# A change to a kernel

A Trainium2 kernel in raw Bass. Each change is traced through the code before it is run; then its result is given, and at the end why.

## The inputs

From the reference program:

~~~python
kernel_name = 'mk_gnn_preln_d2_gnn_r32_e39a25'
~~~

The reference program's inputs, by name, type and shape:

~~~text
x: float32 [3125, 128]
src: int32 [103125]
dst: int32 [103125]
edge_attr_64: float32 [103125, 64]
L0_gnn_W1: float32 [128, 256]
L0_gnn_a_src1: float32 [256]
L0_gnn_a_dst1: float32 [256]
L0_gnn_b1: float32 [256]
L0_gnn_W2: float32 [256, 128]
L0_gnn_a_src2: float32 [128]
L0_gnn_a_dst2: float32 [128]
L0_gnn_b2: float32 [128]
L1_gnn_W: float32 [128, 128]
L1_gnn_att_src: float32 [128]
L1_gnn_att_dst: float32 [128]
L1_gnn_bias: float32 [128]
L1_gnn_We: float32 [64, 128]
L1_gnn_be: float32 [128]
~~~

## The kernel

This version passes the check below. Parts that the changes do not touch are left out, as marked.

~~~python
from collections import namedtuple
from contextlib import ExitStack
import concourse.bass as bass
from concourse import mybir
def gat_stack_kernel(nc, x, edges, apart, W1, a_src1, a_dst1, b1, W2, a_src2, a_dst2, b2,
                     W3, a_src3, a_dst3, b3, out):
    fp32, bf16 = mybir.dt.float32, mybir.dt.bfloat16
    i32, u8, fp8 = mybir.dt.int32, mybir.dt.uint8, mybir.dt.float8e3
    ALU, ACT, AX = mybir.AluOpType, mybir.ActivationFunctionType, mybir.AxisListType
    MAX_OVER_PARTITIONS = bass.bass_isa.ReduceOp.max
    N, D = x.shape
    E = edges.shape[0]
    H1 = W1.shape[1]
    KH = H1 // 128
    P = 125
    T = N // P
    WQ = 5
    NW = N // WQ
    WC = T * WQ
    WG = NW // P
    TW = P // WQ
    SLOTS = 256
    REAL = SLOTS - WQ
    KC = SLOTS // 128
# ... lines 25 to 31 left out
    CD = CT * P
    CW = CD // WQ
    RING = 8
# ... lines 35 to 37 left out
    EX = EP + T
    U = 10
# ... lines 40 to 43 left out
    MAGIC = 12582912.0
    assert T * P == N and NW * WQ == N and WG * P == NW and EP * P == E and NS * SAMPLE == EP
    assert EX % U == 0 and WC == P
# ... lines 47 to 49 left out
    WMAX = 21
    COLS = 128
    OH = COLS * WMAX * KC
    SCRATCH = 13312
# ... lines 54 to 59 left out
    with ctx:
        def sb(name, shape, dt=fp32):
            return ctx.enter_context(nc.sbuf_tensor(name, shape, dt))
        def sem(name):
            return ctx.enter_context(nc.semaphore(name))
# ... lines 65 to 71 left out
        scratch = sb("scratch", [128, SCRATCH])
        edge_sb = sb("edge_sb", [P, EP, 2], i32)
        gathered = sb("gathered", [P, WG, SLOTS * 2], i32)
        gath4 = gathered[:, :, :].rearrange("p g (e c) -> p g e c", c=2)
        key_lo = sb("key_lo", [128, WG, P, KC], bf16)
        key_col = sb("key_col", [128, WG, P, KC], bf16)
# ... lines 78 to 95 left out
        win_base = sb("win_base", [P, WG])
        start_f = sb("start_f", [P, WG])
        start_i = sb("start_i", [P, WG], i32)
        covered = sb("covered", [P, 2])
# ... lines 100 to 108 left out
        mvc = sb("mvc", [P, CT, 2])
        rstd = sb("rstd", [P, T])
        nbias = sb("nbias", [P, T])
        numbers = sb("numbers", [P, P])
        neghalf = sb("neghalf", [P, T])
        ab = [sb(f"ab{L}", [P, T, 2]) for L in range(3)]
        ext = sb("ext", [P, 2])
        extg = [sb(f"extg{i}", [P, 2]) for i in range(2)]
        ext_all = sb("ext_all", [P, 2])
        wide_ext = [sb(f"wide_ext{i}", [P, 2]) for i in range(2)]
        spread = [sb(f"spread{i}", [P, 2]) for i in range(2)]
        within = sb("within", [P, 3])
        span = sb("span", [P, 3])
        a_neg = sb("a_neg", [P, T])
        a_leak = sb("a_leak", [P, T])
        tau_a = sb("tau_a", [P, 1])
        sigma = [sb(f"sigma{i}", [P, 1]) for i in range(2)]
        tau = [sb(f"tau{i}", [P, 1]) for i in range(2)]
        shift = [sb(f"shift{i}", [P, 1]) for i in range(2)]
        a_unit = [sb(f"a_unit{i}", [P, T]) for i in range(2)]
        b_low = [sb(f"b_low{i}", [P, T]) for i in range(2)]
        b_cut = [sb(f"b_cut{i}", [P, T]) for i in range(2)]
        b_rest = sb("b_rest", [P, T])
        g_row = [sb(f"g_row{i}", [P, T]) for i in range(2)]
        r_src = [sb(f"r_src{i}", [P, T]) for i in range(2)]
        r_neg = [sb(f"r_neg{i}", [P, T]) for i in range(2)]
        e_src = [sb(f"e_src{i}", [P, T]) for i in range(2)]
        back_of = [sb(f"back_of{i}", [P, T]) for i in range(2)]
        e_top = sb("e_top", [P, CT])
        uv = sb("uv", [P, 2, CT])
        back = sb("back", [P, CT])
        kappa = sb("kappa", [P, T])
        rz = sb("rz", [P, CT])
        featT0 = sb("featT0", [D, CT * P])
        ga = [gathered[:, :, :].rearrange("p g e -> p (g e)").bitcast(fp32)[:, i * CD:(i + 1) * CD] for i in range(2)]
        ext_rows = gathered[:, :, :].rearrange("p g e -> p (g e)").bitcast(fp32)[:, 2 * CD:2 * CD + 2 * P]
        sc_b = scratch[:, :].bitcast(bf16)
        win_dst = hA[:, :, :].rearrange("p t f -> p (t f)")[:, 0:NW]
        after_first = scratch[0:P, 0:NW]
        steps = scratch[0:P, NW:NW + NS + 1]
        step_up = scratch[0:P, 704:704 + P]
        below = scratch[0:P, 832:832 + WG * NS].rearrange("p (g k) -> p g k", g=WG)
# ... lines 151 to 156 stand in the diff
                   for i in range(2)]
        g_lo, g_col, g_hi, g_dst, g_win, g_shift = (scratch[0:P, i * EX:(i + 1) * EX] for i in range(6))
        g_at = 6 * EX
        g_iota = scratch[0:P, g_at:g_at + WQ * WC]
        g_plane = scratch[0:P, g_at + 640:g_at + 640 + WQ * WC]
        g_kept = scratch[0:P, g_at + 1280 + U * 3 * P:g_at + 1440 + U * 3 * P].bitcast(fp8)[:, 0:WQ * WC].rearrange(
            "p (t w q) -> p t w q", t=T, w=WQ)
        g_hot = scratch[0:P, g_at + 1280:g_at + 1280 + U * 3 * P].bitcast(bf16).rearrange(
            "p (u k c) -> p u k c", u=U, k=6)
        ring = [scratch[0:P, i * CD:(i + 1) * CD] for i in range(RING + 1)]
        slot = [ring[s % RING if s < T - 1 else RING] for s in range(T)]
        at = (RING + 1) * CD
        top_a = scratch[0:P, at:at + CD]
        rest_sb = scratch[0:P, at + CD:at + 2 * CD]
        side_b = rest_sb
        at += 2 * CD
        raw = scratch[0:P, at:at + CT * HW].rearrange("p (t f) -> p t f", f=HW)
        at += CT * HW
        agg = scratch[0:P, at:at + CT * D].rearrange("p (t f) -> p t f", f=D)
        at += CT * D
        gn = scratch[0:P, at:at + CT * D].rearrange("p (t f) -> p t f", f=D)
        at += CT * D
        featT = scratch[0:D, at:at + CD]
        at += CD
        h1T = scratch[:, at:at + KH * CD].rearrange("p (k n) -> p k n", k=KH)
        at += KH * CD
# ... lines 183 to 189 stand in the diff
        zk = ps[0:P, SMALL + 24:SMALL + 24 + 3 * CT].rearrange("p (i t) -> p i t", i=3)
        def tiles(at, n=CT, width=P, rows=P):
            return ps[0:rows, at:at + 128 * n].rearrange("p (t c) -> p t c", c=128)[:, :, 0:width]
        def acc_at(t):
            return 512 * (t // 3) + HW * (t % 3)
        ROWU, TOP1, TOP0, WORK, NEW = 1024, 1664, 2304, 3072, 3072
        ROWV = TOP1
        def work_at(i):
            return WORK + 128 * i
        def new_at(t):
            return NEW + 512 * (t // 3) + AW * (t % 3)
        acc3 = [ps[0:P, 0:3 * HW].rearrange("p (t f) -> p t f", f=HW),
                ps[0:P, 512:512 + 2 * HW].rearrange("p (t f) -> p t f", f=HW)]
        new3 = [ps[0:P, NEW:NEW + 3 * AW].rearrange("p (t f) -> p t f", f=AW),
                ps[0:P, NEW + 512:NEW + 512 + 2 * AW].rearrange("p (t f) -> p t f", f=AW)]
        PREP, VEC, CNT, COV = 2560, 2048, 3584, 3648
        DIF, KEYS0, KEYS_AT = 3072, (0, 512), (3584, 3584 + KC * P)
        G0T, AB0 = 3584, 3584 + 4 * P
        HALF = [(0, 12, 0), (12, WMAX, 2048)]
        LAST_AT = 3072
        IOTA = 1536
        iota_ps = ps[:, IOTA:IOTA + COLS * LANES // 2].bitcast(bf16).rearrange("p (c n) -> p c n", c=COLS)
        def place(t, j):
            return LAST_AT if j and t == NT - 1 else HALF[j][2]
        edges_in = sem("edges_in")
        x_in = sem("x_in")
        weights_in = sem("weights_in")
        consts = sem("consts")
        iota_ready = sem("iota_ready")
        iota_copied = sem("iota_copied")
        dve_consts = sem("dve_consts")
        before_ok = sem("before_ok")
        steps_ps = sem("steps_ps")
        steps_sb = sem("steps_sb")
        first_in = sem("first_in")
        before_sum = sem("before_sum")
        start_lin = sem("start_lin")
# ... lines 227 to 232 stand in the diff
        held_lin = sem("held_lin")
        general_ok = sem("general_ok")
        keys_T = sem("keys_T")
        keys_sb = sem("keys_sb")
        prep_T = sem("prep_T")
        prep_sb = sem("prep_sb")
        prep_v = sem("prep_v")
        prep_done = sem("prep_done")
        hots_ok = sem("hots_ok")
        half_ok = [sem("half0_ok"), sem("half1_ok")]
        half_out = [sem("half0_out"), sem("half1_out")]
        gen_lin = sem("gen_lin")
        gen_hots = sem("gen_hots")
        gen_mm = sem("gen_mm")
        gen_sum = sem("gen_sum")
        gen_kept = sem("gen_kept")
        gen_out = sem("gen_out")
        gen_over = sem("gen_over")
        gen_plane = sem("gen_plane")
        gen_stored = sem("gen_stored")
        counts_done = sem("counts_done")
        g0_ready = sem("g0_ready")
        g0_T = sem("g0_T")
        g0_sb = sem("g0_sb")
        ab0_ps = sem("ab0_ps")
        ab_ready = sem("ab_ready")
        h_ones = sem("h_ones")
        ext_lin = sem("ext_lin")
        ext_ready = sem("ext_ready")
        ext_out = sem("ext_out")
        ext_in = sem("ext_in")
        extg_ready = sem("extg_ready")
        scal_lin = sem("scal_lin")
        sig_ready = sem("sig_ready")
        unit_ready = sem("unit_ready")
        cut_ready = sem("cut_ready")
        back_low = sem("back_low")
        all_ready = sem("all_ready")
        within_lin = sem("within_lin")
        mode_ready = sem("mode_ready")
        b2_added = sem("b2_added")
# ... lines 274 to 389 left out
        def _(sp):
# ... lines 391 to 394 left out
            for k in range(KH):
                sp.dma_start(b1c[:, k:k + 1], b1[128 * k:128 * (k + 1)].unsqueeze(1)).then_inc(weights_in, 16)
            for i, a in enumerate((a_src1, a_dst1)):
                for k in range(KH):
                    sp.dma_start(av1[:, k, i:i + 1], a[128 * k:128 * (k + 1)].unsqueeze(1)).then_inc(weights_in, 16)
            for v, pair in ((av2, (a_src2, a_dst2)), (av3, (a_src3, a_dst3))):
                for i, a in enumerate(pair):
                    sp.dma_start(v[:, i:i + 1], a.unsqueeze(1)).then_inc(weights_in, 16)
            sp.dma_start(b2r[:, :], b2.unsqueeze(0).broadcast_to([P, D])).then_inc(weights_in, 16)
            sp.dma_start(b3r[:, :], b3.unsqueeze(0).broadcast_to([P, D])).then_inc(weights_in, 16)
            sp.wait_ge(first_in, 16)
            sp.dma_start(xr[:, :, :], x_v).then_inc(x_in, 16)
            sp.wait_ge(gather_in, 16 * (WG - 1))
# ... lines 408 to 417 left out
            def ga_load(q):
# ... lines 419 to 424 left out
                sp.dma_start(ga[q % 2], g_d[L, c * CD:(c + 1) * CD].unsqueeze(0).broadcast_to([P, CD])
# ... lines 426 to 429 left out
            def spread_extremes(e):
                sp.wait_ge(ext_out, 16 * (e + 1))
                sp.dma_start(ext_rows, ext_d[e, :].unsqueeze(0).broadcast_to([P, 2 * P])).then_inc(ext_in, 16)
# ... lines 433 to 466 left out
            def careful():
# ... lines 468 to 471 left out
                with sp.If(sp.value_load(general[0:1, 0:1], min_val=0, max_val=1)):
                    with sp.Fori(0, P) as b:
                        first = sp.snap(b * WQ * WQ)
                        sp.wait_ge(gen_plane, b + 1)
                        sp.dma_start(rest_d[:, :, bass.ds(first, WQ * WQ)],
# ... lines 477 to 483 left out
                                sp.wait_ge(rest_pe, (L * NC + c) * T + s + 1)
                                sp.dma_start(rest_sb, rest_d[:, bass.ds(tile, 1), bass.ds(first, CD)].rearrange(
                                    "p t d -> p (t d)")).then_inc(rest_in, 16)
                for c in range(NC):
                    sp.wait_ge(careful_y, c + 1)
                    sp.dma_start(out_v[:, c * CT:(c + 1) * CT, :], xr[:, c * CT:(c + 1) * CT, :]).then_inc(out_done, 16)
                sp.wait_ge(out_done, 16 * (2 * NC + 1))
            sp.wait_ge(mode_ready, 1)
            with sp.If(sp.value_load(slow[0:1, 0:1], min_val=0, max_val=1)):
                careful()
            sp.wait_ge(out_done, 16 * (NC + 1))
        @block.gpsimd
        def _(pool):
            g = nc.gpsimd
            g.iota(win_dst, [[WQ, NW]], 0, channel_multiplier=0,
                   allow_small_or_imprecise_dtypes=True).then_inc(consts, 1)
            g.iota(win_base[:, :], [[WQ * P, WG]], 0, channel_multiplier=WQ,
                   allow_small_or_imprecise_dtypes=True).then_inc(consts, 1)
            g.iota(gath4[:, :, REAL:SLOTS, :], [[WQ * P, WG], [1, WQ], [0, 2]], 0,
                   channel_multiplier=WQ).then_inc(consts, 1)
            g.memset(ident[:, :], 1.0).then_inc(consts, 1)
            pool.wait_ge(consts, 4)
            g.affine_select(out=ident[:, :], in_=ident[:, :], compare_op=ALU.is_equal, fill=0.0, base=0,
                            pattern=[[-1, 128]], channel_multiplier=1).then_inc(consts, 1)
            pool.wait_ge(consts, 5)
            g.affine_select(out=step_up, in_=ident[0:P, 0:P], compare_op=ALU.not_equal, fill=-1.0, base=1,
                            pattern=[[-1, P]], channel_multiplier=1).then_inc(consts, 1)
            g.memset(neghalf[:, :], -0.5).then_inc(consts, 1)
            g.iota(numbers[:, :], [[1, P]], 0, channel_multiplier=0,
                   allow_small_or_imprecise_dtypes=True).then_inc(consts, 1)
            g.iota(iota_t, [[1, COLS], [0, LANES]], 0, channel_multiplier=0,
                   allow_small_or_imprecise_dtypes=True).then_inc(iota_ready, 1)
            pool.wait_ge(consts, N_CONSTS)
            pool.wait_ge(starts_ok, 1)
            for i in range(WG):
                g.indirect_dma_start(gathered[:, i, 0:2 * REAL], None, edges,
                                     bass.IndirectOffsetOnAxis(ap=start_i[:, i:i + 1], axis=0)
                                     ).then_inc(gather_in if i else first_in, 16)
            def norm_scalars(S, var, mean, r, nb, half, n):
                g.tensor_scalar(r, var, EPS, None, ALU.add).then_inc(S.ln_pool, 1)
                pool.wait_ge(S.ln_pool, n + 1)
                g.tensor_tensor(r, r, half, ALU.pow).then_inc(S.ln_pool, 1)
# ... lines 526 to 531 stand in the diff
                most, least = extg[L % 2][:, 0:1], extg[L % 2][:, 1:2]
                high, low = wide_ext[L % 2][:, 0:1], wide_ext[L % 2][:, 1:2]
                width, margin = spread[L % 2][:, 0:1], spread[L % 2][:, 1:2]
                n = 5 * L
                pool.wait_ge(extg_ready, L + 1)
                g.tensor_tensor(width, most, least, ALU.add).then_inc(scal_lin, 1)
                g.tensor_scalar(sigma[L % 2][:, :], most, least, (1.0 - SLOPE) / 2, ALU.subtract,
                                ALU.mult).then_inc(scal_lin, 1)
                pool.wait_ge(scal_lin, n + 1)
                g.tensor_scalar(margin, width, 0.5 if L else 0.0, None, ALU.mult).then_inc(scal_lin, 1)
                pool.wait_ge(scal_lin, n + 3)
                g.tensor_scalar(wide_ext[L % 2][:, :], extg[L % 2][:, :], margin, None, ALU.add).then_inc(scal_lin, 1)
                pool.wait_ge(scal_lin, n + 4)
                g.tensor_scalar(tau_a[:, :], low, 0.3, None, ALU.mult).then_inc(scal_lin, 1)
                pool.wait_ge(scal_lin, n + 5)
                g.tensor_scalar(tau[L % 2][:, :], high, -0.7, tau_a[:, :], ALU.mult, ALU.add).then_inc(sig_ready, 1)
            def units(L, t0, t1):
                g.tensor_scalar(a_unit[L % 2][:, t0:t1], ab[L][:, t0:t1, 0], wide_ext[L % 2][:, 1:2], 1.0 / UNIT,
                                ALU.add, ALU.mult).then_inc(unit_ready, 1)
            def cuts(L, t0, t1):
                g.tensor_scalar(b_cut[L % 2][:, t0:t1], ab[L][:, t0:t1, 1], wide_ext[L % 2][:, 1:2], 1.0 - SLOPE,
                                ALU.min, ALU.mult).then_inc(cut_ready, 1)
            def backs(L, t0, t1, n):
                if t0 == 0:
                    pool.wait_ge(sig_ready, L + 1)
                    g.tensor_tensor(shift[L % 2][:, :], sigma[L % 2][:, :], tau[L % 2][:, :], ALU.add).then_inc(back_lin, 1)
                g.tensor_scalar(b_low[L % 2][:, t0:t1], ab[L][:, t0:t1, 1], wide_ext[L % 2][:, 1:2], None, ALU.subtract)
                pool.wait_ge(cut_ready, n + 1)
                g.tensor_tensor(b_rest[:, t0:t1], ab[L][:, t0:t1, 1], b_cut[L % 2][:, t0:t1],
                                ALU.subtract).then_inc(back_lin, 1)
                pool.wait_ge(back_lin, n + 1 + (L + 1))
                g.tensor_scalar(back_of[L % 2][:, t0:t1], b_rest[:, t0:t1], shift[L % 2][:, :], None,
                                ALU.subtract).then_inc(back_low, 1)
            def block_product(q, s):
                pool.wait_ge(rowmax_ok, pool_no(q, s) + 1)
                g.tensor_tensor(slot[s], slot[s], C5[:, q % NC, s, :], ALU.mult).then_inc(pool_done, 1)
            def scaled(S, q):
                pool.wait_ge(S.rz_ready, q + 1)
                pool.wait_ge(S.feat_T, min(q, NC))
                g.tensor_tensor(agg, raw[:, :, 0:D], rz[:, :].unsqueeze(2).broadcast_to([P, CT, D]),
                                ALU.mult).then_inc(S.raw_used, 1)
            def post(S, q, part, done):
                L, c = q // NC, q % NC
                xc = xr[:, c * CT:(c + 1) * CT, :]
                if L == 1 and part == 0:
# ... lines 577 to 585 left out
                elif part == 0:
                    scaled(S, q)
                elif part == 1:
                    pool.wait_ge(S.raw_used, q + 1)
                    g.tensor_tensor(xc, xc, agg, ALU.add).then_inc(S.res_lin, 1)
                else:
                    pool.wait_ge(S.res_lin, c + 1)
                    g.tensor_tensor(xc, xc, b3r[:, :].unsqueeze(1).broadcast_to([P, CT, D]),
                                    ALU.add).then_inc(done, 1)
            def scale_tiles(L, t0):
# ... lines 596 to 598 left out
                g.tensor_tensor(hB3[:, t0:t1, :], hA[:, t0:t1, :],
                                e_src[L % 2][:, t0:t1].unsqueeze(2).broadcast_to([P, CT, HW]),
                                ALU.mult).then_inc(y_scaled, 1)
            def last_bias():
                xc = xr[:, (NC - 1) * CT:T, :]
                pool.wait_ge(F.g_ready, NC)
                g.tensor_tensor(xc, xc, b3r[:, :].unsqueeze(1).broadcast_to([P, CT, D]), ALU.add).then_inc(b3_added, 1)
# ... lines 606 to 644 left out
            def careful():
# ... lines 646 to 650 left out
                g.tensor_tensor(xr[:, :, :], xr[:, :, :], b2r[:, :].unsqueeze(1).broadcast_to([P, T, D]),
                                ALU.add).then_inc(careful_b2, 1)
                pool.wait_ge(careful_b2, 1)
                for L in range(LAYERS):
                    pool.wait_ge(careful_ext, L + 1)
                    g.partition_all_reduce(extg[0][:, :], ext[:, :], P, MAX_OVER_PARTITIONS).then_inc(careful_extg, 1)
                    for c in range(NC):
                        for part in range((1, 2, 3)[L]):
                            post(K, L * NC + c, part, careful_y)
            pool.wait_ge(mode_ready, 1)
            with pool.If(pool.value_load(slow[0:1, 0:1], min_val=0, max_val=1)):
                careful()
        @block.vector
        def _(dve):
            v = nc.vector
            v.memset(ones_f[:, :], 1.0)
            v.memset(zeros[:, :], 0.0).then_inc(dve_consts, 1)
            v.memset(steps[:, NS:NS + 1], 1.0).then_inc(dve_consts, 1)
            dve.wait_ge(edges_in, 16)
            v.tensor_copy(sampled[:, :], sample_i[:, :]).then_inc(start_lin, 1)
            dve.wait_ge(start_lin, 1)
            dve.wait_ge(consts, N_CONSTS)
            v.tensor_scalar(after_first, win_dst, sampled[:, 0:1], None, ALU.is_gt).then_inc(before_ok, 1)
            dve.wait_ge(before_sum, 1)
            picked = ps[0:P, CNT:CNT + 32 * WG].rearrange("p (g k) -> p g k", g=WG)
            v.tensor_tensor(below, picked[:, :, 0:NS], win_base[:, :].unsqueeze(2).broadcast_to([P, WG, NS]),
                            ALU.is_lt).then_inc(start_lin, 1)
            dve.wait_ge(start_lin, 2)
            v.tensor_reduce(start_f[:, :], below, AX.X, ALU.add).then_inc(start_lin, 1)
            dve.wait_ge(start_lin, 3)
            v.scalar_tensor_tensor(start_f[:, :], picked[:, :, NS], float(NS), start_f[:, :], ALU.mult,
                                   ALU.add).then_inc(start_lin, 1)
            dve.wait_ge(start_lin, 4)
            v.tensor_scalar(start_f[:, :], start_f[:, :], float(SAMPLE), float(1 - SAMPLE - SAMPLE * NS),
                            ALU.mult, ALU.add).then_inc(start_lin, 1)
            dve.wait_ge(start_lin, 5)
            v.tensor_scalar(start_i[:, :], start_f[:, :], 0.0, float(E - REAL), ALU.max,
                            ALU.min).then_inc(starts_ok, 1)
            v.memset(hA[:, :, D:HW], 1.0).then_inc(h_ones, 1)
            def node_statistics():
                dve.wait_ge(x_in, 16)
                for t in range(T):
                    last = v.bn_stats(bn6[:, t, :], xr[:, t, :])
                last.then_inc(F.ln_lin, 1)
                dve.wait_ge(F.ln_lin, 1)
# ... lines 696 to 725 stand in the diff
                first, last_w = SPLIT[t % JT], SPLIT[t % JT + 1]
                w0, w1_ = 0, last_w - first
                if part is not None:
                    w0, w1_ = HALF[part][0], min(HALF[part][1], w1_)
                if t > 1 and w0 == 0:
                    dve.wait_ge(half_ok[1], t - 1)
                for n, (hot, key, m) in enumerate(((hot_lo[i], key_lo, COLS), (hot_col[i], key_col, P))):
                    if t % JT == 0:
                        dve.wait_ge(keys_sb, 2 * c + n + 1)
                    last = v.tensor_tensor(hot[:, w0:w1_, :, :],
                                           key[:, c, first + w0:first + w1_, :].unsqueeze(2).broadcast_to(
                                               [128, w1_ - w0, m, LANES]),
                                           iota_ps[:, 0:m, :].unsqueeze(1).broadcast_to([128, w1_ - w0, m, LANES]),
                                           ALU.is_equal)
                last.then_inc(hots_ok, 1)
# ... lines 741 to 748 stand in the diff
            def extremes(L, t0, t1, most=None):
                a = ab[L][:, t0:t1, 0]
                v.tensor_scalar(a_neg[:, t0:t1], a, -1.0, None, ALU.mult).then_inc(ext_lin, 1)
                return v.tensor_reduce(ext[:, 0:1] if most is None else most, a, AX.X, ALU.max)
            def extremes_early(L):
                if L:
                    dve.wait_ge(F.new_sb, (L - 1) * NC + EARLY_TILES // CT)
                    dve.wait_ge(ext_out, 16 * (2 * L - 1))
                else:
                    dve.wait_ge(ab_ready, len(FEATS))
                t1 = EARLY_TILES if L else T
                extremes(L, 0, t1)
                dve.wait_ge(ext_lin, EXT_NO[L])
                v.tensor_reduce(ext[:, 1:2], a_neg[:, 0:t1], AX.X, ALU.max).then_inc(ext_ready, 1)
            def extremes_late(L):
                dve.wait_ge(F.new_sb, L * NC)
                dve.wait_ge(ext_out, 16 * 2 * L)
                last = extremes(L, EARLY_TILES, T, most_held[:, 1:2] if L == 1 else None)
                if L == 1:
                    last.then_inc(held_lin, 1)
                    dve.wait_ge(held_ok, NC)
                    v.tensor_reduce(most_held[:, 0:1], held[:, :], AX.X, ALU.max).then_inc(held_lin, 1)
                    dve.wait_ge(held_lin, 2)
                    v.scalar_tensor_tensor(ext[:, 0:1], most_held[:, 0:1], BIG, most_held[:, 1:2], ALU.add, ALU.max)
                dve.wait_ge(ext_lin, EXT_NO[L] + 1)
                v.tensor_reduce(ext[:, 1:2], a_neg[:, EARLY_TILES:T], AX.X, ALU.max).then_inc(ext_ready, 1)
            def over_nodes(e, into, done):
                dve.wait_ge(ext_in, 16 * (e + 1))
                v.tensor_reduce(into[:, :], ext_rows.rearrange("p (n i) -> p i n", i=2), AX.X, ALU.max).then_inc(done, 1)
            def first_scalars():
                most, least = extg[0][:, 0:1], extg[0][:, 1:2]
                high, low = wide_ext[0][:, 0:1], wide_ext[0][:, 1:2]
                dve.wait_ge(extg_ready, 1)
                v.tensor_tensor(spread[0][:, 0:1], most, least, ALU.add).then_inc(scal_lin, 1)
                v.tensor_scalar(sigma[0][:, :], most, least, (1.0 - SLOPE) / 2, ALU.subtract,
                                ALU.mult).then_inc(scal_lin, 1)
                v.tensor_copy(wide_ext[0][:, :], extg[0][:, :]).then_inc(scal_lin, 2)
                dve.wait_ge(scal_lin, 4)
                v.tensor_scalar(tau_a[:, :], low, 0.3, None, ALU.mult).then_inc(scal_lin, 1)
                v.tensor_scalar(b_cut[0][:, :], ab[0][:, :, 1], low, 1.0 - SLOPE, ALU.min, ALU.mult).then_inc(cut_ready, 1)
                v.tensor_scalar(a_unit[0][:, :], ab[0][:, :, 0], low, 1.0 / UNIT, ALU.add,
# ... lines 790 to 792 left out
            def set_mode(L):
                width, ok = spread[L % 2][:, 0:1], within[:, 0:1]
                if L:
                    dve.wait_ge(all_ready, L)
                    if L == 1:
# ... lines 798 to 800 left out
                        v.tensor_scalar(general[0:1, 0:1], counts_fit[:, :], 0.0, None, ALU.is_equal).then_inc(general_ok, 1)
                    for i in range(2):
                        dve.wait_ge(within_lin, 3 * L - 2 + i)
                        v.tensor_scalar(ok, ext_all[:, i:i + 1], wide_ext[L % 2][:, i:i + 1], ok, ALU.is_le,
                                        ALU.mult).then_inc(within_lin, 1)
                    dve.wait_ge(within_lin, 3 * L)
                    v.tensor_scalar(ok, width, SPAN_LIMIT / 2, ok, ALU.is_le, ALU.mult).then_inc(within_lin, 1)
                else:
                    dve.wait_ge(sig_ready, 1)
                    v.tensor_scalar(ok, width, SPAN_LIMIT, covers[:, :], ALU.is_le, ALU.mult).then_inc(within_lin, 1)
                if L == LAYERS - 1:
                    dve.wait_ge(within_lin, 3 * L + 1)
                    dve.wait_ge(general_ok, 2)
                    v.tensor_scalar(slow[:, :], within[0:1, 0:1], 0.0, None, ALU.is_equal).then_inc(mode_ready, 1)
# ... lines 815 to 845 left out
            def maxima(S, q, part, scale, low):
                tc = slice(q % NC * CT, (q % NC + 1) * CT)
                if part == 0:
                    dve.wait_ge(S.top_T, q + 1)
                    v.tensor_reduce(mu[:, :], tiles(WORK), AX.X, ALU.max).then_inc(S.top_max, 1)
                elif part == 1:
# ... lines 852 to 854 left out
                elif part == 2:
# ... lines 856 to 864 left out
            def fast_maxima(q, part):
                L, c = q // NC, q % NC
                if part == 1:
                    dve.wait_ge(back_low, LINES[L, 0 if L == 0 or c < EARLY_TILES // CT else EARLY_TILES])
                if part < 3:
                    maxima(F, q, part, UNIT, b_low[L % 2])
                else:
                    back_factor(q)
            def sums_inverse(S, q, part):
                z, r = zk[:, 1, :] if q // NC == LAYERS - 1 else zk[:, 0, :], zk[:, 2, :]
                scale = kappa[:, q % NC * CT:(q % NC + 1) * CT]
                if part == 0:
# ... lines 877 to 881 left out
                elif part == 1:
# ... lines 883 to 921 left out
            def chunk(q):
                L, c = q // NC, q % NC
                for s in range(T):
# ... lines 925 to 933 left out
                    if q:
                        at_ = post_at(q)
                        for part in range(4):
                            if at_.chain[part] == s:
                                fast_maxima(q - 1, part)
                        if s == at_.z[0]:
                            dve.wait_ge(kappa_ready, q)
                        for part in range(3):
                            if s == at_.z[part]:
                                sums_inverse(F, q - 1, part)
# ... lines 944 to 967 left out
            def last_result():
                q = Q - 1
                for part in range(4):
                    fast_maxima(q, part)
# ... lines 972 to 1006 left out
            def general_counts():
                dve.wait_ge(general_ok, 2)
                dve.wait_ge(edges_in, 32)
                with dve.If(dve.value_load(general[0:1, 0:1], min_val=0, max_val=1)):
# ... lines 1011 to 1018 left out
                    for t in range(T):
                        then(v.tensor_scalar(g_lo[:, EP + t:EP + t + 1], win_base[:, 0:1], 1.0 / WQ, float(P * t),
                                             ALU.mult, ALU.add))
                    then(v.tensor_scalar(g_lo[:, EP:EX], g_lo[:, EP:EX], MAGIC, MAGIC, ALU.add, ALU.subtract))
                    then(v.tensor_copy(g_dst[:, EP:EX], g_lo[:, EP:EX]))
                    then(v.tensor_scalar(g_hi, g_lo, 1.0 / P, -0.5 + 0.5 / P, ALU.mult, ALU.add))
                    then(v.tensor_scalar(g_hi, g_hi, MAGIC, MAGIC, ALU.add, ALU.subtract))
                    then(v.scalar_tensor_tensor(g_lo, g_hi, -float(P), g_lo, ALU.mult, ALU.add))
                    then(v.tensor_scalar(g_win, g_dst, 1.0 / WQ, -0.5 + 0.5 / WQ, ALU.mult, ALU.add))
                    then(v.tensor_scalar(g_win, g_win, MAGIC, MAGIC, ALU.add, ALU.subtract))
                    then(v.scalar_tensor_tensor(g_col, g_hi, float(WQ), g_dst, ALU.mult, ALU.add))
                    then(v.scalar_tensor_tensor(g_col, g_win, float(WC - WQ), g_col, ALU.mult, ALU.add))
                    for w in range(WQ):
                        then(v.tensor_scalar(g_iota[:, WC * w:WC * (w + 1)], numbers[:, :], float(WC * w), None,
                                             ALU.add))
                    then(v.tensor_copy(g_shift, g_col))
                    HAND = EX // U
                    for part in range(NC):
                        with dve.Fori(0, T) as j:
                            b = dve.snap(j + part * T)
                            with dve.Fori(0, HAND) as i:
                                dve.wait_ge(gen_mm, b * HAND + i + 1)
                                for u in range(U):
                                    e = bass.ds(i * U + u, 1)
                                    v.tensor_scalar(g_hot[:, u, 0, :], g_iota[:, 0:P], g_lo[:, e], None, ALU.is_equal)
                                    last = v.tensor_scalar(g_hot[:, u, 1:6, :].rearrange("p k c -> p (k c)"), g_iota,
                                                           g_shift[:, e], None, ALU.is_equal)
# ... lines 1046 to 1048 left out
                            for w in range(WQ):
                                last = v.tensor_scalar(
                                    g_plane.rearrange("p (t w q) -> p t w q", t=T, w=WQ)[:, :, w, :],
                                    ps[0:P, 128 * w:128 * w + WC].rearrange("p (t q) -> p t q", q=WQ),
                                    float(CAP), float(CAP), ALU.max, ALU.subtract)
# ... lines 1054 to 1056 left out
                            for w in range(WQ):
                                last = v.tensor_scalar(
                                    g_kept[:, :, w, :], ps[0:P, 128 * w:128 * w + WC].rearrange("p (t q) -> p t q", q=WQ),
                                    float(CAP), HALVED, ALU.min, ALU.mult, saturate=False)
                            last.then_inc(gen_kept, 1)
                            dve.wait_ge(gen_kept, b + 1)
                            v.tensor_scalar(C5.bitcast(u8)[:, part, :, bass.ds(j * WQ * WQ, WQ * WQ)],
                                            g_kept.rearrange("p t w q -> p t (w q)").bitcast(u8), 1.0, None, ALU.mult)
                            v.tensor_scalar(g_shift, g_shift, -float(WQ * WC), None, ALU.add).then_inc(gen_out, 1)
# ... lines 1066 to 1077 left out
            def careful_scalars(L):
# ... lines 1079 to 1083 left out
                v.tensor_reduce(ext[:, 0:1], a, AX.X, ALU.max)
                v.tensor_scalar(a_leak[:, :], a, SLOPE, None, ALU.mult)
                dve.wait_ge(careful_lin, 4 * L + 1)
                v.tensor_reduce(ext[:, 1:2], a_neg[:, :], AX.X, ALU.max).then_inc(careful_ext, 1)
# ... lines 1088 to 1090 left out
                v.tensor_scalar(b_low[0][:, :], b, least, None, ALU.subtract)
# ... lines 1092 to 1106 left out
            def careful_chunk(q):
# ... lines 1108 to 1112 left out
                for part in range(3):
                    maxima(K, q, part, span[:, 1:2], b_low[0])
# ... lines 1115 to 1117 left out
                v.tensor_tensor(uv[:, 0, :], b, m_top[:, :], ALU.subtract)
                v.scalar_tensor_tensor(uv[:, 1, :], b, SLOPE, m_top[:, :], ALU.mult, ALU.subtract).then_inc(uv_ready, 1)
# ... lines 1120 to 1153 left out
        def _(act):
# ... lines 1155 to 1184 left out
            def counts_out(t, i):
# ... lines 1186 to 1188 left out
                rows = slice((first + w0) * WQ, (first + w1_) * WQ)
                a_.activation(C5[:, c, :, rows].rearrange("p t (w q) -> p t w q", q=WQ),
                              tiles(place(t, i), w1_ - w0).rearrange("p w (t q) -> p t w q", q=WQ),
# ... lines 1192 to 1398 left out
                        act.wait_ge(K.new_sb, L * NC)
                        act.wait_ge(K.pe_done, L * NC * T)
                    a_.activation(hB3[:, :, :], hA[:, :, :], ACT.Copy).then_inc(h_copied, 1)
                    for c in range(NC):
                        careful_chunk(L * NC + c)
                    careful_sums(L * NC + NC - 1)
                    for s in range(T):
                        after_sums(K, L * NC + NC - 1, CAREFUL[L], s)
            act.wait_ge(mode_ready, 1)
            with act.If(act.value_load(slow[0:1, 0:1], min_val=0, max_val=1)):
                careful()
        @block.tensor
        def _(pe):
            mm, tr = nc.tensor.matmul, nc.tensor.transpose
            pe.wait_ge(start_lin, 1)
            pe.wait_ge(consts, N_CONSTS)
            mm(ps[0:P, DIF:DIF + NS], step_up, sampled[:, :], start=True, stop=True).then_inc(steps_ps, 1)
            pe.wait_ge(before_ok, 1)
            pe.wait_ge(steps_sb, 1)
            for g in range(WG):
                last = mm(ps[0:P, CNT + 32 * g:CNT + 32 * g + NS + 1], after_first[:, P * g:P * (g + 1)], steps,
                          start=True, stop=True)
            last.then_inc(before_sum, 1)
            for i, key in enumerate((k_lo, k_hi)):
                pe.wait_ge(keys_ok, i + 1)
                for k in range(KC):
                    n = KEYS0[i] + 128 * k
                    last = tr(ps[0:128, n:n + P], key[:, 0, 128 * k:128 * (k + 1)], ident[0:P, 0:P])
                last.then_inc(keys_T, 1)
            pe.wait_ge(weights_in, 16 * N_WEIGHTS)
            pe.wait_ge(consts, N_CONSTS)
            for k in range(KH):
                tr(ps[:, PREP + 128 * k:PREP + 128 * (k + 1)], w1[:, 128 * k:128 * (k + 1)], ident[:, :])
            for k in range(KH):
                tr(ps[:, PREP + 256 + 128 * k:PREP + 384 + 128 * k], w2[:, k, 0:D], ident[:, :])
            tr(ps[:, PREP + 512:PREP + 640], w3[:, 0:D], ident[:, :]).then_inc(prep_T, 1)
            pe.wait_ge(prep_sb, 1)
            for k in range(KH):
                mm(ps[:, VEC:VEC + 2], w1T[:, k, :], av1[:, k, :], start=(k == 0), stop=(k == KH - 1))
            for k in range(KH):
                mm(ps[:, VEC + 2 + 2 * k:VEC + 4 + 2 * k], w2T[:, k, :], av2[:, :], start=True, stop=True)
# ... lines 1440 to 1452 stand in the diff
                    for k in range(KC):
                        n = KEYS_AT[i] + P * k
                        last = tr(ps[0:128, n:n + P], key[:, g, 128 * k:128 * (k + 1)], ident[0:P, 0:P])
                    last.then_inc(keys_T, 1)
            def features(r):
                t0, t1 = FEATS[r]
                pe.wait_ge(g0_ready, r + 1)
                pe.wait_ge(keys_sb, 2 * (1 + sum(1 for c in range(NC - 1) if c * JT + KEYS_TILE < FEAT_AT[r])))
                if r:
                    pe.wait_ge(ab_ready, r)
                for t in range(t0, t1):
                    n = G0T + P * (t - t0)
                    last = tr(ps[0:D, n:n + P], hA[:, t, 0:D], ident[0:P, 0:P])
                last.then_inc(g0_T, 1)
            def attention_terms(r):
                t0, t1 = FEATS[r]
                pe.wait_ge(g0_sb, r + 1)
                for t in range(t1 - t0):
                    last = mm(ps[0:P, AB0 + 2 * t:AB0 + 2 * t + 2], featT0[:, P * t:P * (t + 1)], w1v[:, :],
                              start=True, stop=True)
                last.then_inc(ab0_ps, 1)
            def count(t, by_halves=False):
                i, n = t % 2, SPLIT[t % JT + 1] - SPLIT[t % JT]
                for j, (w0, w1_, _) in enumerate(HALF):
                    at_ = place(t, j)
                    if j == 1 and t in FEAT_AT:
                        attention_terms(FEAT_AT.index(t))
                    if j == 0 or by_halves:
                        pe.wait_ge(hots_ok, t + 1 + j)
                    pe.wait_ge(half_out[j], t + 1)
                    for w in range(w0, min(w1_, n)):
                        o = at_ + 128 * (w - w0)
                        for k in range(KC):
                            last = mm(ps[0:128, o:o + WC], hot_lo[i][:, w, :, k], hot_col[i][:, w, :, k],
                                      start=(k == 0), stop=(k == KC - 1))
                    last.then_inc(half_ok[j], 1)
            pe.wait_ge(keys_sb, 2)
            for t in range(NT):
                c, j = t // JT, t % JT
                if t == KEYS_TILE:
                    sum_covered()
# ... lines 1494 to 1505 left out
            def fast_rows(q):
# ... lines 1507 to 1513 left out
                for t in range(CT):
                    if t == CT - 1 and q:
                        pe.wait_ge(F.top_done, q * (T + 1))
                    last = tr(ps[0:P, ROWU + 128 * t:ROWU + 128 * t + P],
                              g_row[L % 2][:, c * CT + t:c * CT + t + 1].broadcast_to([P, P]), ident[0:P, 0:P])
# ... lines 1519 to 1621 left out
            def general_counts():
                pe.wait_ge(general_ok, 2)
                with pe.If(pe.value_load(general[0:1, 0:1], min_val=0, max_val=1)):
                    HAND = EX // U
                    pe.wait_ge(half_out[0], NT + 1)
                    pe.wait_ge(half_out[1], NT + 1)
                    with pe.Fori(0, P) as b:
# ... lines 1629 to 1631 left out
                        with pe.Fori(0, HAND) as i:
                            pe.wait_ge(gen_hots, b * HAND + i + 1)
                            for u in range(U):
                                for w in range(WQ):
# ... lines 1636 to 1641 left out
            def careful_rows(q):
# ... lines 1643 to 1645 left out
                for i, at_ in enumerate((ROWU, ROWV)):
                    for t in range(CT):
                        last = tr(ps[0:P, at_ + 128 * t:at_ + 128 * t + P],
                                  uv[:, i, t:t + 1].broadcast_to([P, P]), ident[0:P, 0:P])
# ... lines 1650 to 1690 left out
def kernel(**inputs):
# ... lines 1692 to 1695 left out
    arrays = {
        "x": inputs["x"],
        "edges": np.stack([inputs["src"], inputs["dst"]], axis=1),
        "apart": inputs["dst"].reshape(125, 25, 33).transpose(2, 0, 1),
# ... lines 1700 to 1714 left out
~~~

## The check

Each version is built for the chip and then run in the instruction-level simulator with its race detector on. The run must end, and the outputs must be finite and agree with the reference within bounds. A version can fail by a data race, a semaphore race, a deadlock, NaN or inf, wrong values, a read of memory that it has not written, or a refusal by the build. The simulator fills memory that was never written with NaN and refuses most reads of bytes that still belong to an earlier tile. The race detector takes semaphore waits and drains, with what follows from them, as order. Queue order serves between TensorE's matmuls and transposes, except in the row-tile case below; on another engine it does not order a compute instruction's write after an earlier compute instruction's read, whatever the distance. It also counts as data races, when nothing orders them, two engines on one PSUM bank and 32-partition quadrant, reads included; two matmuls from different row tiles of one tiling mode into one bank and quadrant; and two Pool instructions in which different Q7 cores both read or both write the same 16 partitions, the cores being counted from each operand's start partition. A wait on an engine's compute instruction covers its earlier compute instructions. Most reads of SBUF or PSUM bytes last written under another tensor's name are refused, padding included.

## Change 1, to the kernel above

~~~diff
--- before.py
+++ after.py
@@ -151,6 +151,7 @@
         src_i, dst_i = gath4[:, :, :, 0], gath4[:, :, :, 1]
         k_lo, k_dl = (gathered[:, :, :].bitcast(fp32).rearrange("p g (e c) -> p g e c", c=2)[:, :, :, i] for i in range(2))
         NSL = WG * SLOTS
+        k_tmp = scratch[0:P, 2 * OH:2 * OH + NSL].rearrange("p (g e) -> p g e", g=WG)
         k_hi, k_ok = (hB[0:P, 512 + i * NSL:512 + (i + 1) * NSL].rearrange("p (g e) -> p g e", g=WG) for i in range(2))
         hot_lo = [sc_b[:, 2 * i * OH:(2 * i + 1) * OH].rearrange("p (g c n) -> p g c n", c=COLS, n=LANES) for i in range(2)]
         hot_col = [sc_b[:, (2 * i + 1) * OH:(2 * i + 1) * OH + P * WMAX * KC].rearrange("p (g c n) -> p g c n", c=P, n=LANES)
@@ -183,7 +184,7 @@
         side = scratch[0:P, at:at + CD]
         side_c = scratch[0:P, at + CD:at + 2 * CD]
         at += 2 * CD
-        assert at <= SCRATCH and g_at + 1440 + U * 3 * P <= SCRATCH and 2 * OH <= SCRATCH
+        assert at <= SCRATCH and g_at + 1440 + U * 3 * P <= SCRATCH and 2 * OH + NSL <= SCRATCH
         ps = ctx.enter_context(nc.psum_tensor("ps", [128, 8 * 512], fp32))
         SMALL = 2944
         mu, e_same, m_top = (ps[0:P, SMALL + 8 * i:SMALL + 8 * i + CT] for i in range(3))
@@ -227,6 +228,10 @@
         starts_ok = sem("starts_ok")
         gather_in = sem("gather_in")
         keys_ok = sem("keys_ok")
+        key_lin = sem("key_lin")
+        clamp_ok = sem("clamp_ok")
+        covered_ok = sem("covered_ok")
+        inside_ok = sem("inside_ok")
         covered_sum = sem("covered_sum")
         flag_ok = sem("flag_ok")
         held_ok = sem("held_ok")
@@ -526,6 +531,33 @@
                 g.tensor_scalar(nb, mean, -1.0, None, ALU.mult).then_inc(S.ln_pool, 1)
                 pool.wait_ge(S.ln_pool, n + 3)
                 g.tensor_tensor(nb, nb, r, ALU.mult).then_inc(S.ln_ready, 1)
+            def late_keys():
+                hi, lo, dl, ok, tmp, src, dst = (plane[:, 1:WG, :] for plane in (k_hi, k_lo, k_dl, k_ok, k_tmp, src_i, dst_i))
+                pool.wait_ge(gather_in, 16 * (WG - 1))
+                g.tensor_copy(dl, dst).then_inc(key_lin, 1)
+                g.tensor_copy(lo, src).then_inc(key_lin, 1)
+                pool.wait_ge(key_lin, 1)
+                g.tensor_tensor(dl, dl, win_base[:, 1:WG].unsqueeze(2).broadcast_to([P, WG - 1, SLOTS]),
+                                ALU.subtract).then_inc(key_lin, 1)
+                pool.wait_ge(key_lin, 2)
+                g.tensor_scalar(hi, lo, 1.0 / P, -0.5 + 0.5 / P, ALU.mult, ALU.add).then_inc(key_lin, 1)
+                pool.wait_ge(key_lin, 3)
+                g.tensor_scalar(ok, dl, float(WQ - 1), 0.0, ALU.min, ALU.max).then_inc(clamp_ok, 1)
+                pool.wait_ge(key_lin, 4)
+                g.tensor_scalar(hi, hi, MAGIC, None, ALU.add).then_inc(key_lin, 1)
+                pool.wait_ge(key_lin, 5)
+                g.tensor_scalar(hi, hi, -MAGIC, None, ALU.add).then_inc(key_lin, 1)
+                pool.wait_ge(key_lin, 6)
+                g.tensor_scalar(tmp, hi, -float(P), None, ALU.mult).then_inc(key_lin, 1)
+                g.tensor_scalar(hi, hi, float(WQ), 1.0, ALU.mult, ALU.add).then_inc(key_lin, 1)
+                pool.wait_ge(key_lin, 7)
+                g.tensor_tensor(lo, lo, tmp, ALU.add).then_inc(keys_ok, 1)
+                pool.wait_ge(key_lin, 8)
+                g.tensor_tensor(hi, hi, dl, ALU.add).then_inc(key_lin, 1)
+                pool.wait_ge(key_lin, 9)
+                pool.wait_ge(inside_ok, 1)
+                g.tensor_tensor(hi, hi, ok, ALU.mult).then_inc(keys_ok, 1)
+            late_keys()
             pool.wait_ge(F.ln_stats, 1)
             norm_scalars(F, mv[:, :, 1], mv[:, :, 0], rstd[:, :], nbias[:, :], neghalf[:, :], 0)
             def scalars(L):
@@ -696,30 +728,34 @@
                 for t in range(T):
                     last = v.bn_aggr(mv[:, t, :], bn6[:, t, :])
                 last.then_inc(F.ln_stats, 1)
-            def keys(g0, g1):
-                part, n = min(g0, 1), 5 + 6 * min(g0, 1)
-                hi, lo, dl, ok, src, dst = (plane[:, g0:g1, :] for plane in (k_hi, k_lo, k_dl, k_ok, src_i, dst_i))
+            def first_keys():
+                hi, lo, dl, ok, src, dst = (plane[:, 0, :] for plane in (k_hi, k_lo, k_dl, k_ok, src_i, dst_i))
                 v.tensor_scalar(hi, src, 1.0 / P, -0.5 + 0.5 / P, ALU.mult, ALU.add).then_inc(start_lin, 1)
-                v.tensor_tensor(dl, dst, win_base[:, g0:g1].unsqueeze(2).broadcast_to([P, g1 - g0, SLOTS]),
-                                ALU.subtract).then_inc(start_lin, 1)
-                dve.wait_ge(start_lin, n + 1)
+                v.tensor_scalar(dl, dst, win_base[:, 0:1], None, ALU.subtract).then_inc(start_lin, 1)
+                dve.wait_ge(start_lin, 6)
                 v.tensor_scalar(hi, hi, MAGIC, MAGIC, ALU.add, ALU.subtract).then_inc(start_lin, 1)
-                dve.wait_ge(start_lin, n + 2)
+                dve.wait_ge(start_lin, 7)
                 v.tensor_scalar(ok, dl, 0.0, None, ALU.is_ge).then_inc(start_lin, 1)
-                dve.wait_ge(start_lin, n + 3)
+                dve.wait_ge(start_lin, 8)
                 v.scalar_tensor_tensor(lo, hi, -float(P), src, ALU.mult, ALU.add).then_inc(keys_ok, 1)
-                dve.wait_ge(start_lin, n + 4)
+                dve.wait_ge(start_lin, 9)
                 v.scalar_tensor_tensor(ok, dl, float(WQ - 1), ok, ALU.is_le, ALU.mult).then_inc(start_lin, 1)
-                dve.wait_ge(keys_ok, 3 * part + 1)
+                dve.wait_ge(keys_ok, 1)
                 v.scalar_tensor_tensor(hi, hi, float(WQ), dl, ALU.mult, ALU.add).then_inc(start_lin, 1)
-                dve.wait_ge(start_lin, n + 6)
+                dve.wait_ge(start_lin, 11)
                 v.scalar_tensor_tensor(hi, hi, 1.0, ok, ALU.add, ALU.mult).then_inc(keys_ok, 1)
-                v.tensor_reduce(covered[:, part:part + 1], ok, AX.XY, ALU.add).then_inc(keys_ok, 1)
+                v.tensor_reduce(covered[:, 0:1], ok, AX.X, ALU.add).then_inc(covered_ok, 1)
+            def late_inside():
+                ok, dl = k_ok[:, 1:WG, :], k_dl[:, 1:WG, :]
+                dve.wait_ge(clamp_ok, 1)
+                v.tensor_tensor(ok, ok, dl, ALU.is_equal).then_inc(inside_ok, 1)
+                dve.wait_ge(inside_ok, 1)
+                v.tensor_reduce(covered[:, 1:2], ok, AX.XY, ALU.add).then_inc(covered_ok, 1)
             dve.wait_ge(iota_ready, 1)
             v.tensor_copy(ps[:, IOTA:IOTA + COLS * LANES // 2],
                           hB[:, 0:COLS * LANES // 2]).then_inc(iota_copied, 1)
             dve.wait_ge(first_in, 16)
-            keys(0, 1)
+            first_keys()
             dve.wait_ge(iota_copied, 1)
             def one_hots(t, part=None):
                 c, i = t // JT, t % 2
@@ -741,8 +777,7 @@
             for t in range(KEYS_TILE):
                 one_hots(t)
             node_statistics()
-            dve.wait_ge(gather_in, 16 * (WG - 1))
-            keys(1, WG)
+            late_inside()
             one_hots(KEYS_TILE)
             dve.wait_ge(covered_sum, 1)
             v.tensor_scalar(covers[:, :], ps[0:P, COV:COV + 1], float(E + N), None, ALU.is_equal).then_inc(flag_ok, 1)
@@ -1440,13 +1475,14 @@
             mm(ps[:, VEC + 6:VEC + 8], w3T[:, :], av3[:, :], start=True, stop=True).then_inc(prep_v, 1)
             pe.wait_ge(prep_done, 1)
             def sum_covered():
-                pe.wait_ge(keys_ok, 6)
+                pe.wait_ge(covered_ok, 2)
                 mm(ps[0:P, COV:COV + 1], ones_f[:, :], covered[:, 0:1], start=True, stop=False)
                 mm(ps[0:P, COV:COV + 1], ones_f[:, :], covered[:, 1:2], start=False, stop=True).then_inc(covered_sum, 1)
             def rounds_before(t):
                 return sum(1 for f in FEAT_AT if f < t)
             def transpose_keys(g, t):
                 pe.wait_ge(flag_ok, 1)
+                pe.wait_ge(keys_ok, 4)
                 if rounds_before(t):
                     pe.wait_ge(ab_ready, rounds_before(t))
                 for i, key in enumerate((k_lo, k_hi)):
~~~

### Trace

**1. Hunks in order.**
- `k_tmp` is a new fp32 plane at `scratch[0:P, 2*OH:2*OH+NSL]`.
- The scratch assert adds `NSL`.
- Semaphores `key_lin`, `clamp_ok`, `covered_ok` and `inside_ok` are new.
- Pool gains `late_keys()` ahead of `pool.wait_ge(F.ln_stats, 1)`. It writes planes 1..WG-1 of `k_lo`, `k_dl`, `k_hi`, `k_ok` and `k_tmp`, and increments `keys_ok` twice.
- DVE's `keys(g0, g1)` becomes `first_keys()` for plane 0 and `late_inside()` for the rest. The `covered` reductions now increment `covered_ok`.
- DVE's call after `node_statistics()` loses its `gather_in` wait.
- PE: `sum_covered` waits `covered_ok` 2, and `transpose_keys` adds `keys_ok` 4.

**2. Sizes.** `WC = T*WQ` and `WC == P` give T = 25, so N = 3125, NW = 625 and WG = 5. NSL = 5·256 = 1280, and OH = 128·21·2 = 5376. `k_tmp` covers words 10752 to 12032, below 13312. `hot_col[1]` ends at 3·5376 + 125·42 = 21378 bf16, which is 10689 words, so no one-hot overlaps it. `after_first`, `steps`, `step_up` and `below` lie far lower. The later layer planes near word 11000 are chunk work that follows the counts, and PE's `keys_ok` 4 wait follows the last read of `tmp`. The bytes of `tmp` are written by Pool before Pool reads them, under the name `scratch`.

**3. Operands on Pool.** All of `late_keys` is SBUF: `gathered`, `hB`, `scratch` and `win_base`. No PSUM operand appears. Every operand starts at partition 0, so core k serves the same 16 partitions in each instruction. The int32 to fp32 copies are in place over the same bytes.

**4. Does the arithmetic change?** The quotient is rounded with `MAGIC` in two fp32 steps. `lo = src - P*hi`. `hi = (WQ*hi + 1 + dl)*ok`, the old value. The old `ok` was 0 ≤ dl ≤ 4; the new one is `clamp(dl) == dl`, which is the same test. Values agree.

**5. `key_lin` counts by hand.** dl copy is 1, lo copy is 2, and wait 1 precedes the subtraction (3). Wait 2 precedes the `hi` scale (4), which reads `lo`. Wait 3 precedes the clamp, which reads `dl`. Wait 4 precedes hi+MAGIC (5), wait 5 hi-MAGIC (6), and wait 6 the `tmp` product (7). The next instruction is `g.tensor_scalar(hi, hi, float(WQ), 1.0, ...)` (8). Wait 7 comes only after that, before `lo + tmp`. Wait 8 precedes `hi + dl` (9), and wait 9 the final product. Every read after a write has its wait.

**6. Is every write after a read ordered too?** `lo` is rewritten after wait 7, which covers the read of `lo` at 4. `ok` is rewritten by DVE after `clamp_ok`. The pair left is:
`g.tensor_scalar(tmp, hi, -float(P), ...).then_inc(key_lin, 1)`
`g.tensor_scalar(hi, hi, float(WQ), 1.0, ...).then_inc(key_lin, 1)`
The first reads `hi` planes 1..4 and the second overwrites those bytes. The last wait before both is `key_lin` 6, which covers hi-MAGIC and not the `tmp` read. `wait_ge(key_lin, 7)` would cover that read, but it stands behind the write. Queue order on Pool does not order a write after an earlier read under the check. The Trainium skill's GPSIMD page also says that an instruction's completion does not hold back the next Pool instruction.

**7. Could lockstep cores excuse it?** Each core does touch only its own partitions in both instructions, so stale data on silicon is unlikely. The check's rule makes no such exception. DVE's `first_keys` shows the matching case guarded: `lo` reads `hi`, then `dve.wait_ge(keys_ok, 1)` stands before `hi` is rewritten. Pool's chain has no counterpart. This is an unordered pair on every schedule.

**8. Who increments `keys_ok`?** DVE adds 1 at `lo` and 1 at `hi` of plane 0; Pool adds 1 at `lo` and 1 at the last `hi`. PE waits `keys_ok` 1 and 2 for the plane-0 transposes, and DVE waits 1. Does Pool's `lo` increment follow DVE's two? Before it Pool waits only `gather_in` 64 and its own `key_lin`; `inside_ok`, the tie to DVE, is waited later. So PE's wait for 2 can be met by DVE's `lo` plus Pool's `lo`, with plane-0 `hi` unfinished. That is a second fault, of the semaphore kind. In program order on Pool it comes after the `hi` overwrite of step 6.

**9. Removed waits.** DVE's `gather_in` wait is replaced by `clamp_ok`, which Pool raises only after its own `gather_in` wait. `late_inside` reads `dl` after the subtraction through the same increment. `covered_ok` reaches 2 from DVE alone, so `sum_covered` is sound. `transpose_keys` at 4 needs all four increments, the last of which follows `inside_ok`.

**10. Deadlock?** Pool waits for `inside_ok`. DVE reaches it after the early one-hots and `x_in`; the x load waits only for `first_in` in the printed lines. The first `F.ln_stats` wait on Pool comes later. No printed cycle appears.

**11. Weighing.** Two ordering faults remain. The overwrite of `hi` while the `tmp` read is uncovered is certain and comes before Pool's first `keys_ok` increment, where the mixed-increment fault would show. A data race is the likelier first report, with the semaphore race close behind.

Verdict before the run: it fails with a data race (chance of passing: 5 in 100).

### Result

The version failed with a semaphore race.

~~~text
SemaphoreRace: Pool (I-378) increments semaphore 115:keys_ok from 2 to 3 and is not ordered after DVE (I-1207)'s wait for it >= 1, which can be met by DVE (I-1203) (incremented it to 1) and also by this update: on hardware the wait may pass after either.
~~~

## Trying a fix

Step 8 found it: I-378 is Pool's `lo` increment, and DVE's wait I-1207 counts I-1203, its own `lo`. Pool's final results should count on `key_lin`, which only Pool raises, with PE waiting for 11. Step 6's unordered `hi` overwrite is mended too.

~~~diff
--- before.py
+++ after.py
@@ -550,12 +550,12 @@
                 pool.wait_ge(key_lin, 6)
                 g.tensor_scalar(tmp, hi, -float(P), None, ALU.mult).then_inc(key_lin, 1)
+                pool.wait_ge(key_lin, 7)
                 g.tensor_scalar(hi, hi, float(WQ), 1.0, ALU.mult, ALU.add).then_inc(key_lin, 1)
-                pool.wait_ge(key_lin, 7)
-                g.tensor_tensor(lo, lo, tmp, ALU.add).then_inc(keys_ok, 1)
+                g.tensor_tensor(lo, lo, tmp, ALU.add).then_inc(key_lin, 1)
                 pool.wait_ge(key_lin, 8)
                 g.tensor_tensor(hi, hi, dl, ALU.add).then_inc(key_lin, 1)
-                pool.wait_ge(key_lin, 9)
+                pool.wait_ge(key_lin, 10)
                 pool.wait_ge(inside_ok, 1)
-                g.tensor_tensor(hi, hi, ok, ALU.mult).then_inc(keys_ok, 1)
+                g.tensor_tensor(hi, hi, ok, ALU.mult).then_inc(key_lin, 1)
             late_keys()
             pool.wait_ge(F.ln_stats, 1)
@@ -1483,5 +1483,5 @@
             def transpose_keys(g, t):
                 pe.wait_ge(flag_ok, 1)
-                pe.wait_ge(keys_ok, 4)
+                pe.wait_ge(key_lin, 11)
                 if rounds_before(t):
                     pe.wait_ge(ab_ready, rounds_before(t))
~~~

`keys_ok` is now raised by DVE alone, so its waits for 1 and 2 count only plane 0. On `key_lin` the `hi` scale is 8, `lo` 9, `hi + dl` 10 and the last product 11, all from Pool in order. Wait 7 now guards the `hi` overwrite. The risks are a left-out wait on `keys_ok` above 2 and a left-out reuse of `scratch`; both look unlikely. Chance of passing: 84 in 100.

The patched version passed the check.

The run confirms that the semaphore race is gone with `keys_ok` raised by DVE alone in the printed lines; the patched version was not run on a chip. The patch cures the fault and keeps the late keys on Pool. Moving `pool.wait_ge(key_lin, 7)` orders the `hi` scale after the `tmp` product. The need for that hunk is not proven.

## Why change 1 failed

The rule behind the message: an increment that a wait did not count races with it when it is ordered neither after the wait nor after the increments that the wait counted, and can meet the wait in place of one of them. Pool's `lo` increment is ordered neither after DVE's wait for 1 nor after the DVE `lo` that this wait counts. Before the change `keys` ran on DVE for all planes, so every later increment followed DVE's own wait or the increments that a wait counted.

By the code a chip could be harmed if Pool came first: PE's waits for 1 and 2 could pass early and transpose unfinished plane-0 keys. Not run; all late gathers and Pool's chain would have to outpace DVE's short chain.

The trace in hindsight. Step 8 reached the cause but ranked it second, and built it on PE's wait for 2, where the message names DVE's wait for 1. That wait was listed there and not tested. Its list of Pool's waits also omitted `consts` and `starts_ok`, which do not change the result.

Steps 6, 7 and 11 called the overwrite of `hi` after the `tmp` read a certain data race, and the verdict rested on it. The failing run reported a semaphore race instead, at a Pool instruction behind that pair. The patched version orders the pair, so its pass does not show whether the pair alone would be reported.

For the chip, step 6's sentence from the GPSIMD page is true, but it does not make this pair a hazard: the page's hazard needs a different core's partitions. The page says that core k starts N+1 as it finishes its share of N, and both instructions start at partition 0, so each core reads its `hi` before overwriting it. Step 7 rightly noted the matching partitions, and that the check's rule as given makes no exception for them.

To carry over. When part of a producer's work moves to another engine but keeps the old semaphore, test every wait on it, the lowest thresholds and the old engine's own waits included, against each new increment that is ordered neither after that wait nor after the increments that the wait counts.
